# A change to a kernel

A Trainium2 kernel in Tile. Each change is traced through the code before it is run; then its result is given, and at the end why.

## The inputs

The reference program's inputs, by name, type and shape:

~~~text
x: float32 [2, 1024, 256]
ctx_1024: float32 [2, 77, 256]
mask_BxSxS2_ik1: int32 [2, 1024, 77]
L0_attn_Wq: float32 [256, 256]
L0_attn_Wk: float32 [256, 256]
L0_attn_Wv: float32 [256, 256]
L0_attn_rel_table: float32 [511, 16]
L0_attn_gamma: float32 [256]
L0_attn_beta: float32 [256]
L0_xattn_Wq: float32 [16, 256, 16]
L0_xattn_Wk: float32 [16, 256, 16]
L0_xattn_Wv: float32 [16, 256, 16]
L0_xattn_Wu: float32 [256, 256]
L0_xattn_bu: float32 [256]
L0_ffn_W1: float32 [8, 256, 1024]
L0_ffn_b1: float32 [8, 1024]
L0_ffn_W2: float32 [8, 1024, 256]
L0_ffn_b2: float32 [8, 256]
L0_ffn_gate_W: float32 [256, 8]
L0_ffn_shared_W: float32 [256, 256]
L0_ffn_shared_b: float32 [256]
L0_ffn_gamma: float32 [256]
L0_ffn_beta: float32 [256]
~~~

## The kernel

This version passes the check below. Parts that the changes do not touch are left out, as marked.

~~~python
from contextlib import ExitStack
import concourse.bass as bass
import concourse.tile as tile
from concourse import mybir
from concourse.masks import make_identity
from concourse._compat import with_exitstack
F32 = mybir.dt.float32
I32 = mybir.dt.int32
AF = mybir.ActivationFunctionType
ALU = mybir.AluOpType
AX = mybir.AxisListType
P = 128
B = 2
S = 1024
D = 256
H = 16
DH = 16
N = B * S
NT = N // P
QT = S // P
NG = 4
T2 = 77
E = 8
HID = 1024
NH = HID // P
LAG = 10
NP = (2 * N - E * P) // (2 * P)
NS = (2 * N + E * (P - 1)) // P
LEAST = 2 * N // P
NTE = NP + NS - 2 * NP
EB = N // P
FLAT = 510
M_TAB = 1016
@with_exitstack
def decoder_kernel(
# ... lines 36 to 52 left out
    f_b1: bass.AP,
    f_w2: bass.AP,
    f_b2: bass.AP,
    f_gate: bass.AP,
    f_sw: bass.AP,
# ... lines 58 to 61 left out
):
    nc = tc.nc
    const = ctx.enter_context(tc.tile_pool(name="const", bufs=1))
    small = ctx.enter_context(tc.tile_pool(name="small", bufs=4))
    work = ctx.enter_context(tc.tile_pool(name="work", bufs=2))
    psum = ExitStack()
    ctx.enter_context(psum)
    def banks(name, bufs):
        return psum.enter_context(tc.tile_pool(name=name, bufs=bufs, space=bass.MemoryType.PSUM))
    ring = banks("ring", 8)
    def one(name):
        return ring.tile([P, 512], F32, tag="one", name=name)
    by_dve, by_act = nc.vector.tensor_copy, nc.scalar.copy
    moments, tokens = {}, {}
    dram = ctx.enter_context(tc.tile_pool(name="dram", bufs=1, space=bass.MemoryType.DRAM))
    xnd = dram.tile([N, D], F32, name="xnd")
    pairs = dram.tile([2 * N, D], F32, name="pairs")
    xs = const.tile([P, NT, D], F32, name="xs")
    xf = x.rearrange("b s d -> (b s) d")
    outf = out.rearrange("b s d -> (b s) d")
    def load_x(c):
        nc.sync.dma_start(
            out=xs[:, 4 * c : 4 * c + 4, :],
            in_=xf[512 * c : 512 * c + 512, :].rearrange("(t p) d -> p t d", p=P),
        )
    def load_rows(src, name, cols, pool=const, eng=nc.scalar):
        t = pool.tile([P, 2, cols], F32, name=name)
        eng.dma_start(out=t, in_=src.rearrange("(kc p) f -> p kc f", p=P))
        return t
    def load_bcast(src, name, pool=const):
        t = pool.tile([P, D], F32, name=name)
        nc.sync.dma_start(out=t, in_=src.rearrange("(o d) -> o d", o=1).to_broadcast([P, D]))
        return t
    def load_heads(src, name, pool, eng):
        t = pool.tile([P, 2, H, DH], F32, name=name)
        for kc in range(2):
            eng.dma_start(
                out=t[:, kc, :, :], in_=src[:, kc * P : (kc + 1) * P, :].rearrange("h p k -> p h k")
            )
        return t.rearrange("p kc h k -> p kc (h k)")
    ident = const.tile([P, P], F32, name="ident")
    nhalf = const.tile([P, NT], F32, name="nhalf")
    xnT = const.tile([P, 2, N], F32, name="xnT")
    keep = ExitStack()
    kp = keep.enter_context(tc.tile_pool(name="keep", bufs=1))
    bias_o = kp.tile([P, B, QT, D], F32, name="bias_o")
    att = ExitStack()
    at1 = att.enter_context(tc.tile_pool(name="at1", bufs=1))
    at2 = att.enter_context(tc.tile_pool(name="at2", bufs=2))
    first = ExitStack()
    fst = first.enter_context(tc.tile_pool(name="fst", bufs=1))
    def norm_scale(mv, n, eps):
        r = small.tile([P, 4], F32, tag="rstd", name="rstd")
        nc.vector.tensor_scalar(r[:, :n], mv[:, :, 1], eps, None, ALU.add)
        nc.gpsimd.tensor_tensor(r[:, :n], r[:, :n], nhalf[:, :n], ALU.pow)
        return r
    def stats(src, n):
        st = small.tile([P, 4, 6], F32, tag="bnst", name="bnst")
        mv = small.tile([P, 4, 2], F32, tag="bnmv", name="bnmv")
        for t in range(n):
            nc.vector.bn_stats(st[:, t, :], src[:, t, :])
            nc.vector.bn_aggr(mv[:, t, :], st[:, t, :])
        return mv[:, :n, :]
    def measure(c, ts=range(4), src=None):
        if src is None:
            src = xs[:, 4 * c : 4 * c + 4, :]
        if c not in moments:
            moments[c] = (
                small.tile([P, 4, 6], F32, tag="bnst", name=f"bnst{c}"),
                small.tile([P, 4, 2], F32, tag="bnmv", name=f"bnmv{c}"),
            )
        st, mv = moments[c]
        for t in ts:
            nc.vector.bn_stats(st[:, t, :], src[:, t, :])
            nc.vector.bn_aggr(mv[:, t, :], st[:, t, :])
    def deviation(c, eps=1e-5):
        tokens[c] = norm_scale(moments[c][1], 4, eps)
    def offsets(c, live=None, dst=None):
        mv, r = moments.pop(c)[1], tokens[c]
        if live is not None:
            nc.vector.tensor_tensor(r[:, :4], r[:, :4], live, ALU.mult)
        off = small.tile([P, 4], F32, tag="off", name=f"off{c}")
        nc.vector.scalar_tensor_tensor(off, mv[:, :, 0], -1.0, r[:, :4], ALU.mult, ALU.mult)
        if dst is None:
            dst = work.tile([P, 4, D], F32, tag="xn", name="xn")
        tokens[c] = r, off, dst
    def scale(c, ts=range(4), src=None):
        r, off, xn = tokens[c]
        if src is None:
            src = xs[:, 4 * c : 4 * c + 4, :]
        for t in ts:
            nc.scalar.activation(
                xn[:, t, :], src[:, t, :], AF.Identity,
                bias=off[:, t : t + 1], scale=r[:, t : t + 1],
            )
    def turned(c, kc, copy):
        xn = tokens[c][2]
        pt = one("pxT")
        for t in range(4):
            nc.tensor.transpose(
                pt[:, t * P : (t + 1) * P], xn[:, t, kc * P : (kc + 1) * P], ident
            )
        copy(xnT[:, kc, 512 * c : 512 * c + 512], pt)
    def add_rows(c, row):
        src = xs[:, 4 * c : 4 * c + 4, :]
        nc.gpsimd.tensor_tensor(src, src, row.unsqueeze(1).to_broadcast([P, 4, D]), ALU.add)
    def affine_residual(o, dst, c, gamma, eps):
        mv = stats(o, 4)
        r = norm_scale(mv, 4, eps)
        for t in range(4):
            nc.vector.scalar_tensor_tensor(
                o[:, t, :], o[:, t, :], mv[:, t, 0:1], gamma, ALU.subtract, ALU.mult
            )
        for t in range(4):
            nc.vector.scalar_tensor_tensor(
                dst[:, t, :], o[:, t, :], r[:, t : t + 1], xs[:, 4 * c + t, :], ALU.mult, ALU.add
            )
    scrap = const.tile([P, 6048], F32, name="scrap")
    tab = scrap[:, :M_TAB]
    flat_of = at1.tile([P, 1], F32, name="flat_of")
    vaug = at1.tile([P, QT, H, 32, B], F32, name="vaug")
    own, extra, use = (
        [const.tile([P, 1], F32, name=f"{n}{i}") for i in range(2)] for n in ("own", "extra", "use")
    )
    shifts = [at1.tile([P, 4, NG, 32], F32, name=f"shift{i}") for i in range(2)]
    vx = const.tile([P, B, H, 2, DH], F32, name="vx")
    hsel = const.tile([P, 4], F32, name="hsel")
    wqk, raws = {}, {}
    ordered = tc.manual_schedule(
        engines={nc.tensor.engine, nc.vector.engine, nc.scalar.engine, nc.gpsimd.engine}
    )
    ordered.__enter__()
    make_identity(nc, ident)
    nc.gpsimd.memset(nhalf, -0.5)
    load_x(0)
    for name, src in (("wk", a_wk), ("wq", a_wq)):
        raws[name] = load_rows(src, f"{name}raw", D, fst)
    load_x(1)
    wv = load_rows(a_wv, "wv", D, fst, nc.sync)
    load_x(2)
    load_x(3)
    for a in range(8):
        nc.sync.dma_start(out=flat_of[16 * a : 16 * a + 16, :], in_=a_relT[:, FLAT : FLAT + 1])
    cx = fst.tile([P, B, D], F32, name="cx")
    for b in range(B):
        nc.sync.dma_start(out=cx[:T2, b, :], in_=context[b])
    cwk = load_heads(c_wk, "cwk", fst, nc.sync)
    cwv = load_heads(c_wv, "cwv", fst, nc.sync)
    mk = fst.tile([P, NT, T2], I32, name="mk")
    nc.sync.dma_start(out=mk, in_=mask.rearrange("b (t p) k -> p (b t) k", p=P))
    beta_a = load_bcast(a_beta, "beta_a")
    i32 = ident.rearrange("p (g r) -> p g r", r=32)
    for i in range(2):
        nc.vector.tensor_reduce(own[i], i32[:, :, DH * i : DH * i + DH], AX.XY, ALU.add)
        nc.vector.tensor_reduce(extra[i], i32[:, :, DH * (1 - i)], AX.X, ALU.add)
        nc.vector.tensor_tensor(use[i], own[i], extra[i], ALU.add)
    nc.vector.tensor_reduce(
        hsel, ident.rearrange("p (a j r) -> p j a r", a=2, j=4), AX.XY, ALU.add
    )
    nc.scalar.mul(hsel, hsel, 0.25)
# ... lines 222 to 233 left out
    def rest_of_loads():
        nc.vector.tensor_copy(tab[:, FLAT - 7 :], flat_of.to_broadcast([P, M_TAB - FLAT + 7]))
        for a in range(8):
            nc.sync.dma_start(
                out=tab[16 * a : 16 * a + 16, : FLAT + 1 - a], in_=a_relT[:, a : FLAT + 1]
            )
    def clear(kt):
        part = vaug[:, kt : kt + 2]
        for k in range(2):
            nc.gpsimd.memset(part[:, k, :, DH:, :], 0.0)
            nc.gpsimd.memset(part[:, k, :, DH, :], 1.0)
    def clear_rest():
        for m in shifts:
            nc.gpsimd.memset(m, 0.0)
        nc.gpsimd.memset(vx, 0.0)
    gamma_a = load_bcast(a_gamma, "gamma_a")
    bu = load_bcast(c_bu, "bu")
    fgw = const.tile([P, 2, E], F32, name="fgw")
    nc.sync.dma_start(out=fgw, in_=f_gate.rearrange("(kc p) f -> p kc f", p=P))
    cwq = load_heads(c_wq, "cwq", const, nc.sync)
    cwu = const.tile([P, 2, D], F32, name="cwu")
    nc.sync.dma_start(out=cwu, in_=c_wu.rearrange("(kc p) f -> p kc f", p=P))
    def scale_tokens(c):
        mv, r = moments.pop(c)[1], tokens[c]
        xn = work.tile([P, 4, D], F32, tag="xn", name="xn")
# ... lines 259 to 285 left out
    def add_values():
        nc.gpsimd.tensor_tensor(vsum, vaug[:, 0, :, 0:DH, :], vaug[:, 1, :, 0:DH, :], ALU.add)
        for kt in range(2, QT):
            nc.gpsimd.tensor_tensor(vsum, vsum, vaug[:, kt, :, 0:DH, :], ALU.add)
# ... lines 290 to 346 left out
    mb = const.tile([P, NT, T2], F32, name="mb")
    live = const.tile([P, NT], F32, name="live")
    cxT = fst.tile([P, 2, B, T2], F32, name="cxT")
    kbd = const.tile([P, 2, B, 4, T2], F32, name="kbd")
    def context_turn():
        pc = one("pc").rearrange("p (kc f) -> p kc f", kc=2)
        for kc in range(2):
            for b in range(B):
                nc.tensor.transpose(
                    pc[:, kc, b * T2 : (b + 1) * T2],
                    cx[:T2, b, kc * P : (kc + 1) * P],
                    ident[:T2, :T2],
                )
        nc.scalar.copy(cxT.rearrange("p kc b t -> p kc (b t)"), pc[:, :, : B * T2])
    def context_keys(G):
        pk = one("pk")
        for kc in range(2):
# ... lines 364 to 378 left out
        for kc in range(2):
# ... lines 380 to 391 left out
    def mask_bias():
        nc.gpsimd.tensor_scalar(mb, mk, 0, -1000000000.0, ALU.is_equal, ALU.mult)
    def find_live():
        nc.vector.tensor_reduce(live, mb, AX.X, ALU.max)
        nc.vector.tensor_scalar(live, live, 0.0, None, ALU.is_ge)
# ... lines 397 to 399 left out
    def project(w, name, j):
# ... lines 401 to 403 left out
        for kc in range(2):
# ... lines 405 to 416 left out
        for i in range(2):
            if j == 0:
                units[w, "k", i] = at2.tile([P, S], F32, tag=f"kT{i}", name=f"kT{i}_{w}")
# ... lines 420 to 424 left out
    def stream_a(n, hh):
        h, r = n // 8, n % 8
        b, g, qb = halves[h]
        if h not in largest:
            largest[h] = at2.tile([P, 4, 4, 2], F32, tag="mx", name=f"mx{h}", bufs=3)
        qt, kh = r // 2, r % 2
        s = one("sA")
        r0, q0 = 32 * hh, 512 * qb + P * qt
# ... lines 433 to 443 left out
    def find_shift(h):
        i = halves[h][1] % 2
        nc.vector.tensor_reduce(
            shifts[i][:, :, :, DH * (1 - i)], largest.pop(h), AX.X, ALU.max, negate=True
        )
    def shift_queries(h):
# ... lines 450 to 452 left out
        qh = at2.tile([P, 512], F32, tag="qB", name=f"qB{h}")
# ... lines 454 to 468 left out
    def stream_b(m, hh):
        h, kt = m // 8, m % 8
        b, g, qb = halves[h]
        r0 = 32 * hh
# ... lines 473 to 480 left out
        powers[m, hh] = atp.tile([P, 512], F32, tag="pt", name="pt")
        nc.scalar.activation(powers[m, hh], s, AF.Exp, scale=1.0 / 16.0)
    sums = {}
    def times_v(m, copy=by_act):
# ... lines 485 to 495 left out
        if kt == 0:
            sums[h] = atp.tile([P, 512], F32, tag="avs", name=f"avs{h}", bufs=2)
            copy(sums[h], av)
            return
        part = atp.tile([P, 512], F32, tag="part", name=f"part{m}", bufs=3)
        copy(part, av)
        nc.gpsimd.tensor_tensor(sums[h], sums[h], part, ALU.add)
    def collect(h):
        b, g, qb = halves[h]
        if (b, qb) not in outs:
            outs[b, qb] = kp.tile([P, 4, D], F32, tag="o", name=f"o{b}{qb}", bufs=2)
        o, avs = outs[b, qb], sums.pop(h)
        rs = small.tile([P, 4, 4], F32, tag="rs", name="rs")
# ... lines 509 to 527 left out
    acc = scrap[:, : NT * D].rearrange("p (t d) -> p t d", d=D)
    PTs, oTs = {}, {}
    def query(c, G, copy):
        pq = one("pq")
        for kc in range(2):
            nc.tensor.matmul(
                pq,
                lhsT=cwq[:, kc, P * G : P * G + P],
                rhs=xnT[:, kc, 512 * c : 512 * c + 512],
                start=(kc == 0),
                stop=(kc == 1),
            )
        copy(qxs[c % 2][:, G, :], pq)
# ... lines 541 to 556 left out
    def masked(i):
        st = sts[i % 4]
        off = mb[:, i, :].unsqueeze(1).to_broadcast([P, 4, T2])
        for k, s in enumerate(scored.pop(i)):
            nc.vector.tensor_tensor(
                st[:, 4 * k : 4 * k + 4, :], s.rearrange("p (j t) -> p j t", t=T2), off, ALU.add
            )
        maxima[i] = small.tile([P, H], F32, tag="cm", name="cm")
        nc.vector.tensor_reduce(maxima[i], st, AX.X, ALU.max)
    def less(i):
        st, cm = sts[i % 4], maxima.pop(i)
        nc.gpsimd.tensor_tensor(st, st, cm.unsqueeze(2).to_broadcast([P, H, T2]), ALU.subtract)
    def exps(i):
        nc.scalar.activation(sts[i % 4], sts[i % 4], AF.Exp)
    def sums_of(i):
        maxima[i] = small.tile([P, H], F32, tag="cs", name="cs")
        nc.vector.tensor_reduce(maxima[i], sts[i % 4], AX.X, ALU.add)
        nc.vector.reciprocal(maxima[i], maxima[i])
    def shares(i):
        st, cs = sts[i % 4], maxima.pop(i)
        nc.gpsimd.tensor_tensor(st, st, cs.unsqueeze(2).to_broadcast([P, H, T2]), ALU.mult)
    def turn(i):
        c, t = i // 4, i % 4
        if c not in PTs:
            PTs[c] = cr2.tile([P, H, 512], F32, tag="PT", name=f"PT{c}")
        st = sts[i % 4]
        for k in range(4):
            pp = one("ppT").rearrange("p (h f) -> p h f", f=P)
            for h in range(4):
                nc.tensor.transpose(pp[:T2, h, :], st[:, 4 * k + h, :], ident)
            nc.scalar.copy(PTs[c][:T2, 4 * k : 4 * k + 4, P * t : P * t + P], pp[:T2, :, :])
    def attend(c, G):
        b, PT = c // 2, PTs[c]
        if c not in oTs:
            oTs[c] = cr2.tile([P, 2, 512], F32, tag="oT", name=f"oT{c}")
# ... lines 592 to 616 left out
    def alive(c):
        return live[:, 4 * c : 4 * c + 4]
    def norm(c):
        scale(c)
        nc.sync.dma_start(
            out=xnd[512 * c : 512 * c + 512, :].rearrange("(t p) d -> p t d", p=P),
            in_=tokens[c][2],
        )
# ... lines 625 to 640 left out
    def choose(g):
        t0, t1 = groups[g]
        ts = slice(t0, t1)
        shape = [P, t1 - t0, E]
        lg = logits[:, ts, :]
        cand = cr1.tile([P, NT // 2, E], F32, tag="cand", name="cand")[:, : t1 - t0, :]
        for i in range(2):
            top, hot = tops[:, i, ts], hots[:, i, ts, :]
            best = cr1.tile([P, NT // 2], F32, tag="best", name="best")[:, : t1 - t0]
# ... lines 650 to 663 left out
    def earlier_than(g):
        t1 = groups[g][0]
        nc.vector.tensor_reduce(
            earlier, taken[:, :t1, :].rearrange("p t e -> p e t"), AX.X, ALU.add
        )
    def rank_of(g):
        t0, t1 = groups[g]
        n = t1 - t0
        prk = one("prk")[:, : n * E].rearrange("p (t e) -> p t e", e=E)
        parts = [(before, taken[:, t0:t1, :], 0)]
# ... lines 674 to 684 left out
    def place(g):
        t0, t1 = groups[g]
        prk = ranked.pop(g)
        n, ts = t1 - t0, slice(t0, t1)
        at = cr1.tile([P, NT // 2, E], F32, tag="at", name="at")[:, :n, :]
        nc.vector.tensor_tensor(at, prk, lane.unsqueeze(1).to_broadcast([P, n, E]), ALU.add)
        sel = cr1.tile([P, 2, NT // 2, E], F32, tag="sel", name="sel")[:, :, :n, :]
# ... lines 692 to 694 left out
        slot = cr1.tile([P, 2 * n], F32, tag=f"slot{n}", name="slot", bufs=2)
# ... lines 696 to 698 left out
        slot_i = cr1.tile([P, 2 * n], I32, tag=f"slot_i{n}", name="slot_i", bufs=2)
        part_i = cr1.tile([P, 2, 2 * n], I32, tag=f"part_i{n}", name="part_i", bufs=2)
        part = rt.tile([P, 2, 2 * n], F32, name=f"part{t0}")
# ... lines 702 to 706 left out
    def hots_of(c, i):
        part, t = placed[max(c - 1, 0)], 4 if c == 1 else 0
        if c not in hot:
            if c == 3:
                hot[c] = last_col, scrap[:, 4096:5120].rearrange("p (j f) -> p j f", j=8)
            else:
                hot[c] = tuple(cr1.tile([P, 8, P], F32, tag=n, name=n) for n in ("col", "row"))
# ... lines 714 to 727 left out
    def invert(c):
        col, row = hot[c]
        pin = inverted[c] = one("pin")[:, :P]
        for j in range(8):
            nc.tensor.matmul(
                pin, lhsT=col[:, j, :], rhs=row[:, j, :], start=(j == 0), stop=(j == 7)
            )
    def filled(c):
        if c == 0:
            nc.vector.tensor_copy(places, inverted[c])
        else:
            nc.vector.tensor_tensor(places, places, inverted[c], ALU.add)
# ... lines 740 to 795 left out
        def on(job, *args):
            return lambda: job(outs[divmod(c, 2)], *args)
        def half(o, u, other, op):
            o2 = o[:, 2 * u : 2 * u + 2, :]
            nc.gpsimd.tensor_tensor(*other(o2, u), op)
        def times_gamma(o2, u):
            return o2, o2, gamma_a.unsqueeze(1).to_broadcast([P, 2, D])
        def plus_x(o2, u):
            x2 = xs[:, 4 * c + 2 * u : 4 * c + 2 * u + 2, :]
            return x2, x2, o2
# ... lines 806 to 840 left out
    for n in range(steps + 1):
# ... lines 842 to 845 left out
        if n == 9:
            first.close()
            atp = att.enter_context(tc.tile_pool(name="atp", bufs=12))
# ... lines 849 to 864 left out
    def out_of(h):
        b, g, qb = halves[h]
        return 2 * b + qb, outs[b, qb]
    def o_stats(h):
        c, o = out_of(h)
        measure(("o", c), range(4), o)
    def o_dev(h):
        deviation(("o", out_of(h)[0]), 1e-3)
    def o_gamma(h):
        c, o = out_of(h)
        mv = moments.pop(("o", c))[1]
        for t in range(4):
            nc.vector.scalar_tensor_tensor(
                o[:, t, :], o[:, t, :], mv[:, t, 0:1], gamma_a, ALU.subtract, ALU.mult
            )
    def o_add(h):
        c, o = out_of(h)
        r = tokens.pop(("o", c))
        for t in range(4):
            x1 = xs[:, 4 * c + t, :]
            nc.vector.scalar_tensor_tensor(x1, o[:, t, :], r[:, t : t + 1], x1, ALU.mult, ALU.add)
    def exps_b(m):
        for stream, hh in turns:
            if stream == "b":
                stream_b(m, hh)
    by = by_act, by_dve
# ... lines 891 to 950 left out
    rt = ctx.enter_context(tc.tile_pool(name="rt", bufs=1))
    fsw = load_rows(f_sw, "fsw", D, rt, nc.sync)
    fsb = load_bcast(f_sb, "fsb", rt)
    b1 = rt.tile([E, HID], F32, name="b1")
    nc.sync.dma_start(out=b1, in_=f_b1)
    logits = rt.tile([P, NT, E], F32, name="logits")
    hots = rt.tile([P, 2, NT, E], F32, name="hots")
    tops = rt.tile([P, 2, NT], F32, name="tops")
    taken = rt.tile([P, NT, E], F32, name="taken")
    earlier = rt.tile([P, E], F32, name="earlier")
    places = rt.tile([P, P], F32, name="places")
    nta = rt.tile([P, 2, 4 + E], F32, name="nta")
    ntb = rt.tile([P, 2, 4 + E], F32, name="ntb")
    twos = rt.tile([P, 1 + E], F32, name="twos")
    share2 = rt.tile([P, E + 1], F32, name="share2")
    last_col = rt.tile([P, 8, P], F32, name="last_col")
    def number(name, pattern, base, mult, shape):
        i = rt.tile(shape, I32, name=f"{name}_i")
        f = rt.tile(shape, F32, name=name)
        def fill():
            nc.gpsimd.iota(i, pattern=pattern, base=base, channel_multiplier=mult)
            nc.gpsimd.tensor_copy(f, i)
        constants.append(fill)
        return f
    constants = []
    ones = rt.tile([P, P], F32, name="ones")
    before = rt.tile([P, P], F32, name="before")
    euler = rt.tile([P, NT], F32, name="euler")
    def triangle():
        nc.gpsimd.affine_select(
            out=before, in_=ones, compare_op=ALU.is_gt, fill=0.0, base=0,
            pattern=[[1, P]], channel_multiplier=-1,
        )
    def zeros():
        nc.gpsimd.memset(euler, 2.718281828459045)
        for t in (nta, ntb, twos, share2):
            nc.gpsimd.memset(t, 0.0)
    rank = number("rank", [[-1, E]], E, 0, [P, E])
    iota_p = number("iota_p", [[1, P]], 0, 0, [P, P])
    row_no = number("row_no", [[0, 1]], 0, 1, [P, 1])
    lane = number("lane", [[N, E]], 0, 0, [P, E])
    thresh = number("thresh", [[P, EB]], 0, 0, [P, EB])
    slot_no = number("slot_no", [[1, NS]], 0, 0, [P, NS])
    pair_no = number("pair_no", [[N, 2], [P, NT]], 1, 1, [P, 2, NT])
    constants += [lambda: nc.gpsimd.memset(ones, 1.0), triangle, zeros]
    crossing = ExitStack()
    cr2 = crossing.enter_context(tc.tile_pool(name="cr2", bufs=2))
    cr1 = crossing.enter_context(tc.tile_pool(name="cr1", bufs=2))
    sts.append(cr2.tile([P, H, T2], F32, name="st3", bufs=1))
    filled_to = rt.tile([P, E, EB], F32, name="filled_to")
    spare = rt.tile([P, 2, E], F32, name="spare")
    ends = rt.tile([P, E], F32, name="ends")
    past = rt.tile([P, NTE, E], F32, name="past")
    over = rt.tile([P, NTE, E], F32, name="over")
    skipped = rt.tile([P, NTE], F32, name="skipped")
    column = rt.tile([P, NS], F32, name="column")
    pick = rt.tile([P, NS], F32, name="pick")
    owner = rt.tile([P, NTE], F32, name="owner")
    owner_i = rt.tile([P, NTE], I32, name="owner_i")
    count_i = rt.tile([P, 1], I32, name="count_i")
    pair = rt.tile([P, NS], F32, name="pair")
    to_row = rt.tile([P, NS], I32, name="to_row")
    from_row = rt.tile([P, NS], I32, name="from_row")
    mine = rt.tile([E, NTE], F32, name="mine")
    b1s = rt.tile([P, NTE, NH], F32, name="b1s")
    held, weights = {}, {}
    def totals():
        pcn = held["pcn"] = one("pcn")[:, :E]
        for k, rhs in enumerate([earlier] + [taken[:, t, :] for t in range(*groups[2])]):
            nc.tensor.matmul(pcn, lhsT=ones, rhs=rhs, start=(k == 0), stop=(k == 4))
    def owners():
        nc.vector.tensor_tensor(
            filled_to,
            held["pcn"].unsqueeze(2).to_broadcast([P, E, EB]),
            thresh.unsqueeze(1).to_broadcast([P, E, EB]),
            ALU.is_gt,
        )
        nc.vector.tensor_reduce(nta[:, 0, 4:], filled_to, AX.X, ALU.add)
        nc.vector.tensor_reduce(nta[:, 1, 4:], filled_to[:, :, 1::2], AX.X, ALU.add)
        nc.vector.tensor_scalar(spare[:, 1, :], nta[:, 0, 4:], -1.0, float(EB), ALU.mult, ALU.add)
        src, dst = nta, ntb
        for k in (1, 2, 4):
# ... lines 1033 to 1036 left out
        nc.vector.tensor_scalar(
            twos[:, 1:], src[:, 1, 4:], 2.0, float(2 * NP), ALU.mult, ALU.min
        )
        nc.vector.tensor_tensor(ends, src[:, 0, 4:], twos[:, 1:], ALU.subtract)
        nc.vector.tensor_tensor(share2[:, :E], twos[:, 1:], twos[:, :E], ALU.subtract)
        for ts, to, no in (
            (slice(0, NP), twos[:, 1:], slot_no[:, 0 : 2 * NP : 2]),
            (slice(NP, NTE), ends, slot_no[:, : NTE - NP]),
        ):
            shape = [P, ts.stop - ts.start, E]
            nc.vector.tensor_tensor(
                past[:, ts, :],
                to.unsqueeze(1).to_broadcast(shape),
                no.unsqueeze(2).to_broadcast(shape),
                ALU.is_le,
            )
        nc.vector.tensor_reduce(owner, past, AX.X, ALU.add)
        nc.vector.tensor_scalar(owner, owner, float(E - 1), None, ALU.min)
        nc.vector.tensor_copy(owner_i, owner)
        nc.vector.tensor_scalar(
            spare[:, 0, :], share2[:, :E], -1.0, float(EB), ALU.mult, ALU.add
        )
        nc.vector.tensor_tensor(spare[:, 1, :], spare[:, 1, :], share2[:, 1:], ALU.add)
        for k, ts in enumerate((slice(0, NP), slice(NP, NTE))):
            nc.vector.tensor_tensor(
                over[:, ts, :],
                past[:, ts, :],
                spare[:, k, :].unsqueeze(1).to_broadcast([P, ts.stop - ts.start, E]),
                ALU.mult,
            )
        nc.vector.tensor_reduce(skipped, over, AX.X, ALU.add)
        nc.vector.tensor_tensor(
            column[:, : 2 * NP].rearrange("p (i k) -> p i k", k=2),
            slot_no[:, : 2 * NP].rearrange("p (i k) -> p i k", k=2),
            skipped[:, :NP].unsqueeze(2).to_broadcast([P, NP, 2]),
            ALU.add,
        )
# ... lines 1074 to 1076 left out
        )
        nc.vector.tensor_scalar(pick, column, row_no[:, 0:1], None, ALU.is_equal)
        nc.vector.tensor_copy(count_i, ends[:, E - 1 : E])
    def pick_columns():
        held["ppk"] = one("ppk")[:, :NS]
        nc.tensor.matmul(held["ppk"], lhsT=places, rhs=pick, start=True, stop=True)
    def rows():
        ppk = held["ppk"]
        nc.vector.tensor_scalar(pair, ppk, 0.0, float(2 * N + 1), ALU.is_equal, ALU.mult)
        nc.vector.scalar_tensor_tensor(pair, pair, -1.0, ppk, ALU.add, ALU.add)
        nc.vector.tensor_copy(to_row, pair)
        nc.vector.tensor_scalar(from_row, to_row, N - 1, None, ALU.bitwise_and)
    def biases():
        nc.vector.tensor_scalar(mine, owner[:E, :], row_no[:E, 0:1], None, ALU.is_equal)
        pb1 = one("pb1")[:, : NTE * NH].rearrange("p (i h) -> p i h", h=NH)
        for h in range(NH):
            nc.tensor.matmul(
                pb1[:, :, h], lhsT=b1[:, h * P : (h + 1) * P], rhs=mine, start=True, stop=True
            )
        nc.vector.tensor_copy(b1s, pb1)
    work_of.update(
        constant=lambda k: constants[k](),
        turn=turn,
        attend=attend,
        output=output,
        stats=lambda c, u: measure(c, (2 * u, 2 * u + 1)),
        dev=deviation,
        off=offsets,
        norm=norm,
        flip=lambda c, kc, e: turned(c, kc, by[e]),
# ... lines 1107 to 1120 left out
    )
    todo.pop(0)
    while todo[0] != "weights":
        name, *args = todo.pop(0).split(":")
        work_of[name](*map(int, args))
    crossing.close()
    wmoe = ctx.enter_context(tc.tile_pool(name="wmoe", bufs=1))
    w1s = [wmoe.tile([P, 2, HID], F32, name=f"w1_{k}") for k in range(3)]
    w2s = [wmoe.tile([P, NH, D], F32, name=f"w2_{k}") for k in range(3)]
    with tc.tile_pool(name="ff1", bufs=1) as ff1, ExitStack() as later:
        b2s = [ff1.tile([P, D], F32, name=f"b2_{k}") for k in range(3)]
        gamma_f = load_bcast(f_gamma, "gamma_f")
        beta_f = load_bcast(f_beta, "beta_f")
        def fetch_weights(i):
            e = nc.sync.value_load(owner_i[0:1, i : i + 1], min_val=0, max_val=E - 1)
            w1, w2, b2 = w1s[i % 3], w2s[i % 3], b2s[i % 3]
            nc.sync.dma_start(
                out=w1, in_=f_w1[bass.ds(e, 1)].rearrange("o (kc p) f -> p (o kc) f", p=P)
            )
            nc.sync.dma_start(
                out=w2, in_=f_w2[bass.ds(e, 1)].rearrange("o (hc p) f -> p (o hc) f", p=P)
            )
            nc.sync.dma_start(out=b2, in_=f_b2[bass.ds(e, 1)].to_broadcast([P, D]))
            return w1, (w2, b2)
        weights = {i: fetch_weights(i) for i in range(2)}
        for name, *args in (word.split(":") for word in todo[1:]):
            work_of[name](*map(int, args))
        ordered.__exit__(None, None, None)
        psum.close()
        ps2, ps1 = banks("ps2", 3), banks("ps1", 2)
        def big(name):
            return ps2.tile([P, 2, 512], F32, tag="big", name=name)
        def two(name):
            return ps1.tile([P, 512], F32, tag="one", name=name)
        wts = ff1.tile([P, 2, NT], F32, name="wts")
        def weigh():
            w0, w1 = wts[:, 0, :], wts[:, 1, :]
            nc.vector.tensor_tensor(w1, tops[:, 1, :], tops[:, 0, :], ALU.subtract)
            nc.gpsimd.tensor_tensor(w1, euler, w1, ALU.pow)
            nc.vector.tensor_scalar(w0, w1, 1.0, None, ALU.add)
            nc.vector.reciprocal(w0, w0)
            nc.vector.tensor_tensor(w1, w1, w0, ALU.mult)
        def finish_shared(c):
            a4 = acc[:, 4 * c : 4 * c + 4, :]
            nc.gpsimd.tensor_tensor(a4, a4, fsb.unsqueeze(1).to_broadcast([P, 4, D]), ALU.add)
            with tc.issue_after(hidden[c + 1].ins):
                nc.scalar.activation(a4, a4, AF.Gelu)
            nc.vector.tensor_scalar(a4, a4, 0.5, None, ALU.mult)
        ff2 = later.enter_context(tc.tile_pool(name="ff2", bufs=1))
        xgs = [ff2.tile([P, 2, D], F32, name=f"xg_{k}") for k in range(3)]
        xgTs = [ff2.tile([P, 2, 2 * P], F32, name=f"xgT_{k}") for k in range(2)]
        hTs = [ff2.tile([P, NH, 2 * P], F32, name=f"hT_{k}") for k in range(2)]
        ys = [ff2.tile([P, 2, D], F32, name=f"y_{k}") for k in range(2)]
        fetched, hidden = {}, {}
        def blocks(i):
            return [2 * i, 2 * i + 1] if i < NP else [NP + i]
        def fetch(i):
            w1, w2b2 = weights.pop(i) if i in weights else fetch_weights(i)
            xg = xgs[i % 3]
            for s, k in enumerate(blocks(i)):
                fetched[i] = nc.gpsimd.indirect_dma_start(
                    out=xg[:, s, :],
                    out_offset=None,
                    in_=xnd[:, :],
                    in_offset=bass.IndirectOffsetOnAxis(
                        ap=from_row[:, k : k + 1], axis=0
                    ),
                )
            return w1, w2b2, xg
        def first_layer(i, w1, xg):
            n = len(blocks(i))
            cols = n * P
            px = two("px")[:, : 2 * cols].rearrange("p (kc f) -> p kc f", kc=2)
            for kc in range(2):
                for s in range(n):
                    nc.tensor.transpose(
                        px[:, kc, s * P : (s + 1) * P], xg[:, s, kc * P : (kc + 1) * P], ident
                    )
            xgT, hT = xgTs[i % 2][:, :, :cols], hTs[i % 2][:, :, :cols]
            nc.vector.tensor_copy(xgT, px)
            group = 8 // n
            for hc in range(NH):
                if hc % group == 0:
                    ph = big("ph").rearrange("p a (h f) -> p (a h) f", f=cols)
                for kc in range(2):
                    nc.tensor.matmul(
                        ph[:, hc % group, :],
                        lhsT=w1[:, kc, hc * P : (hc + 1) * P],
                        rhs=xgT[:, kc, :],
                        start=(kc == 0),
                        stop=(kc == 1),
                    )
                hidden[i] = nc.scalar.activation(
                    hT[:, hc, :], ph[:, hc % group, :], AF.Gelu, bias=b1s[:, i, hc : hc + 1]
                )
            return hT
        def second_layer(i, w2b2, hT):
            w2, b2 = w2b2
            po = two("po2").rearrange("p (s f) -> p s f", s=2)
            y = ys[i % 2]
            n = len(blocks(i))
            for s in range(n):
                for hc in range(NH):
                    nc.tensor.matmul(
                        po[:, s, :],
                        lhsT=hT[:, hc, s * P : (s + 1) * P],
                        rhs=w2[:, hc, :],
                        start=(hc == 0),
                        stop=(hc == NH - 1),
                    )
            nc.vector.tensor_tensor(
                y[:, :n, :], po[:, :n, :], b2.unsqueeze(1).to_broadcast([P, n, D]), ALU.add
            )
            for s, k in enumerate(blocks(i)):
                nc.gpsimd.indirect_dma_start(
                    out=pairs[:, :],
                    out_offset=bass.IndirectOffsetOnAxis(ap=to_row[:, k : k + 1], axis=0),
                    in_=y[:, s, :],
                    in_offset=None,
                    bounds_check=2 * N - 1,
                    oob_is_err=False,
                )
        def tiles(todo, last, got, behind):
            for i in range(*todo):
                w1, w2, xg = got.pop(i)
                hT = first_layer(i, w1, xg)
                if behind is not None:
                    second_layer(*behind)
                if i + 2 < last:
                    got[i + 2] = fetch(i + 2)
                    if i in asides:
                        with tc.issue_after(fetched[i + 2].ins):
                            asides.pop(i)()
                behind = (i, w2, hT)
            return behind
        always = NP + LEAST - 2 * NP
        got = {0: fetch(0), 1: fetch(1)}
        asides = {9: weigh}
        for c in range(4):
            asides[1 + c] = lambda c=c: finish_shared(c)
            asides[5 + c] = lambda c=c: add_rows(c, beta_f)
        behind = tiles((0, 2), always + 2, got, None)
        behind = tiles((2, always), always + 2, got, behind)
        count = nc.values_load(count_i[0:1, 0:1], min_val=always - NP, max_val=NTE - NP)
        def rest(upto):
            second_layer(*tiles((always, upto), upto, dict(got), behind))
        with ExitStack() as otherwise:
            for upto in range(always + 2, NTE + 1):
                if upto == NTE:
                    rest(upto)
                else:
                    with tc.If(count <= upto - NP) as cmp:
                        rest(upto)
                    otherwise.enter_context(cmp.Else())
        land = [w.rearrange("p a f -> p (a f)") for w in w1s + w2s]
        yts = {}
        for c in range(4):
            for i in range(2):
                yt = land[c][:, 4 * D * i : 4 * D * (i + 1)].rearrange("p (t d) -> p t d", d=D)
                r0 = N * i + 512 * c
                (nc.sync, nc.scalar)[i].dma_start(
                    out=yt, in_=pairs[r0 : r0 + 512, :].rearrange("(t p) d -> p t d", p=P)
                )
                yts[c, i] = yt
        for c in range(4):
            a4 = acc[:, 4 * c : 4 * c + 4, :]
            for t in range(4):
                for i in range(2):
                    nc.vector.scalar_tensor_tensor(
                        a4[:, t, :], yts[c, i][:, t, :], wts[:, i, 4 * c + t : 4 * c + t + 1],
                        a4[:, t, :], ALU.mult, ALU.add,
                    )
            if c == 3:
                affine_residual(a4, a4, c, gamma_f, 1e-5)
            else:
                mv = stats(a4, 4)
                r = norm_scale(mv, 4, 1e-5)
                off = small.tile([P, 4], F32, tag="off", name="off")
                nc.vector.scalar_tensor_tensor(
                    off, mv[:, :, 0], -1.0, r[:, :4], ALU.mult, ALU.mult
                )
                for t in range(4):
                    nc.scalar.activation(
                        a4[:, t, :], a4[:, t, :], AF.Identity,
                        bias=off[:, t : t + 1], scale=r[:, t : t + 1],
                    )
                nc.gpsimd.tensor_tensor(
                    a4, a4, gamma_f.unsqueeze(1).to_broadcast([P, 4, D]), ALU.mult
                )
                nc.gpsimd.tensor_tensor(a4, a4, xs[:, 4 * c : 4 * c + 4, :], ALU.add)
            nc.sync.dma_start(
                out=outf[512 * c : 512 * c + 512, :].rearrange("(t p) d -> p t d", p=P), in_=a4
            )
_INS = [
    "x", "ctx_1024", "mask_BxSxS2_ik1", "L0_attn_Wq", "L0_attn_Wk", "L0_attn_Wv",
    "L0_attn_rel_table", "L0_attn_gamma", "L0_attn_beta", "L0_xattn_Wq", "L0_xattn_Wk",
# ... lines 1317 to 1320 left out
def kernel(**inputs):
# ... lines 1322 to 1325 left out
    from concourse.bass_utils import run_bass_kernel_spmd as _run
    nc = _bacc.Bacc("TRN2", target_bir_lowering=False, num_devices=1)
    arrays, args = {}, []
    for name in _INS:
# ... lines 1330 to 1334 left out
        args.append(
            nc.dram_tensor(
# ... lines 1337 to 1339 left out
    args.append(nc.dram_tensor("out_0_dram", (B, S, D), F32, kind="ExternalOutput").ap())
    with _tile.TileContext(nc) as tc:
        decoder_kernel(tc, *args)
    r = _run(nc, [arrays], core_ids=[0])
    return r.results[0]["out_0_dram"]
~~~

## The check

Each version is built for the chip and then run in the instruction-level simulator with its race detector on. The run must end, and the outputs must be finite and agree with the reference within bounds. A version can fail by a data race, a semaphore race, a deadlock, NaN or inf, wrong values, a read of memory that it has not written, or a refusal by the build. The simulator fills memory that was never written with NaN and refuses most reads of bytes that still belong to an earlier tile. Tile gives a tile its slot at its first write; tiles of one tag take their slots in the order in which the code first writes them, while other ready work may be reordered; a deadlock over slots is found when the kernel is built.

## Change 1, to the kernel above

~~~diff
--- before.py
+++ after.py
@@ -75,6 +75,7 @@
     moments, tokens = {}, {}
     dram = ctx.enter_context(tc.tile_pool(name="dram", bufs=1, space=bass.MemoryType.DRAM))
     xnd = dram.tile([N, D], F32, name="xnd")
+    landed = dram.tile([1, 2, 1], F32, name="landed")
     pairs = dram.tile([2 * N, D], F32, name="pairs")
     xs = const.tile([P, NT, D], F32, name="xs")
     xf = x.rearrange("b s d -> (b s) d")
@@ -176,7 +177,7 @@
             nc.vector.scalar_tensor_tensor(
                 dst[:, t, :], o[:, t, :], r[:, t : t + 1], xs[:, 4 * c + t, :], ALU.mult, ALU.add
             )
-    scrap = const.tile([P, 6048], F32, name="scrap")
+    scrap = const.tile([P, 6144], F32, name="scrap")
     tab = scrap[:, :M_TAB]
     flat_of = at1.tile([P, 1], F32, name="flat_of")
     vaug = at1.tile([P, QT, H, 32, B], F32, name="vaug")
@@ -991,7 +992,7 @@
     lane = number("lane", [[N, E]], 0, 0, [P, E])
     thresh = number("thresh", [[P, EB]], 0, 0, [P, EB])
     slot_no = number("slot_no", [[1, NS]], 0, 0, [P, NS])
-    pair_no = number("pair_no", [[N, 2], [P, NT]], 1, 1, [P, 2, NT])
+    pair_no = number("pair_no", [[N, 2], [P, NT]], 2 * N, 1, [P, 2, NT])
     constants += [lambda: nc.gpsimd.memset(ones, 1.0), triangle, zeros]
     crossing = ExitStack()
     cr2 = crossing.enter_context(tc.tile_pool(name="cr2", bufs=2))
@@ -1008,7 +1009,7 @@
     owner = rt.tile([P, NTE], F32, name="owner")
     owner_i = rt.tile([P, NTE], I32, name="owner_i")
     count_i = rt.tile([P, 1], I32, name="count_i")
-    pair = rt.tile([P, NS], F32, name="pair")
+    pair = rt.tile([P, NS], I32, name="pair")
     to_row = rt.tile([P, NS], I32, name="to_row")
     from_row = rt.tile([P, NS], I32, name="from_row")
     mine = rt.tile([E, NTE], F32, name="mine")
@@ -1081,11 +1082,9 @@
         held["ppk"] = one("ppk")[:, :NS]
         nc.tensor.matmul(held["ppk"], lhsT=places, rhs=pick, start=True, stop=True)
     def rows():
-        ppk = held["ppk"]
-        nc.vector.tensor_scalar(pair, ppk, 0.0, float(2 * N + 1), ALU.is_equal, ALU.mult)
-        nc.vector.scalar_tensor_tensor(pair, pair, -1.0, ppk, ALU.add, ALU.add)
-        nc.vector.tensor_copy(to_row, pair)
-        nc.vector.tensor_scalar(from_row, to_row, N - 1, None, ALU.bitwise_and)
+        nc.vector.tensor_copy(pair, held["ppk"])
+        nc.vector.tensor_scalar(from_row, pair, N - 1, None, ALU.bitwise_and)
+        nc.vector.tensor_scalar(to_row, pair, 2 * N, None, ALU.bitwise_xor)
     def biases():
         nc.vector.tensor_scalar(mine, owner[:E, :], row_no[:E, 0:1], None, ALU.is_equal)
         pb1 = one("pb1")[:, : NTE * NH].rearrange("p (i h) -> p i h", h=NH)
@@ -1127,22 +1126,30 @@
     wmoe = ctx.enter_context(tc.tile_pool(name="wmoe", bufs=1))
     w1s = [wmoe.tile([P, 2, HID], F32, name=f"w1_{k}") for k in range(3)]
     w2s = [wmoe.tile([P, NH, D], F32, name=f"w2_{k}") for k in range(3)]
+    spot = xnT.rearrange("p kc n -> p (kc n)")
+    w1s.append(spot[:, :N].rearrange("p (kc f) -> p kc f", kc=2))
+    w2s.append(spot[:, N:].rearrange("p (hc f) -> p hc f", hc=NH))
     with tc.tile_pool(name="ff1", bufs=1) as ff1, ExitStack() as later:
-        b2s = [ff1.tile([P, D], F32, name=f"b2_{k}") for k in range(3)]
+        b2s = [ff1.tile([P, D], F32, name=f"b2_{k}") for k in range(4)]
         gamma_f = load_bcast(f_gamma, "gamma_f")
         beta_f = load_bcast(f_beta, "beta_f")
-        def fetch_weights(i):
+        def fetch_weights(i, parts=2):
             e = nc.sync.value_load(owner_i[0:1, i : i + 1], min_val=0, max_val=E - 1)
-            w1, w2, b2 = w1s[i % 3], w2s[i % 3], b2s[i % 3]
+            w1, w2, b2 = w1s[i % 4], w2s[i % 4], b2s[i % 4]
             nc.sync.dma_start(
                 out=w1, in_=f_w1[bass.ds(e, 1)].rearrange("o (kc p) f -> p (o kc) f", p=P)
             )
-            nc.sync.dma_start(
-                out=w2, in_=f_w2[bass.ds(e, 1)].rearrange("o (hc p) f -> p (o hc) f", p=P)
-            )
-            nc.sync.dma_start(out=b2, in_=f_b2[bass.ds(e, 1)].to_broadcast([P, D]))
+            def second():
+                nc.sync.dma_start(
+                    out=w2, in_=f_w2[bass.ds(e, 1)].rearrange("o (hc p) f -> p (o hc) f", p=P)
+                )
+                nc.sync.dma_start(out=b2, in_=f_b2[bass.ds(e, 1)].to_broadcast([P, D]))
+            if parts == 1:
+                return w1, (w2, b2), second
+            second()
             return w1, (w2, b2)
-        weights = {i: fetch_weights(i) for i in range(2)}
+        *first_set, second_of_0 = fetch_weights(0, 1)
+        weights = {0: tuple(first_set)}
         for name, *args in (word.split(":") for word in todo[1:]):
             work_of[name](*map(int, args))
         ordered.__exit__(None, None, None)
@@ -1166,6 +1173,24 @@
             with tc.issue_after(hidden[c + 1].ins):
                 nc.scalar.activation(a4, a4, AF.Gelu)
             nc.vector.tensor_scalar(a4, a4, 0.5, None, ALU.mult)
+        diag = [
+            scrap[:, NT * D :].rearrange("p (t f) -> p t f", f=P),
+            [
+                work.tile([P, 8, P], F32, tag="xn", name=f"diag{k}")[:, t, :]
+                for k in range(2)
+                for t in range(8)
+            ],
+        ]
+        def weight(i, t):
+            return diag[0][:, t, :] if i == 0 else diag[1][t]
+        made = []
+        def spread(c):
+            made[:] = [None]
+            for t in range(4 * c, 4 * c + 4):
+                for i in range(2):
+                    made[0] = nc.vector.tensor_scalar(
+                        weight(i, t), ident, wts[:, i, t : t + 1], None, ALU.mult
+                    )
         ff2 = later.enter_context(tc.tile_pool(name="ff2", bufs=1))
         xgs = [ff2.tile([P, 2, D], F32, name=f"xg_{k}") for k in range(3)]
         xgTs = [ff2.tile([P, 2, 2 * P], F32, name=f"xgT_{k}") for k in range(2)]
@@ -1175,7 +1200,6 @@
         def blocks(i):
             return [2 * i, 2 * i + 1] if i < NP else [NP + i]
         def fetch(i):
-            w1, w2b2 = weights.pop(i) if i in weights else fetch_weights(i)
             xg = xgs[i % 3]
             for s, k in enumerate(blocks(i)):
                 fetched[i] = nc.gpsimd.indirect_dma_start(
@@ -1186,7 +1210,7 @@
                         ap=from_row[:, k : k + 1], axis=0
                     ),
                 )
-            return w1, w2b2, xg
+            return xg
         def first_layer(i, w1, xg):
             n = len(blocks(i))
             cols = n * P
@@ -1197,7 +1221,11 @@
                         px[:, kc, s * P : (s + 1) * P], xg[:, s, kc * P : (kc + 1) * P], ident
                     )
             xgT, hT = xgTs[i % 2][:, :, :cols], hTs[i % 2][:, :, :cols]
-            nc.vector.tensor_copy(xgT, px)
+            if made:
+                with tc.issue_after(made.pop().ins):
+                    nc.vector.tensor_copy(xgT, px)
+            else:
+                nc.vector.tensor_copy(xgT, px)
             group = 8 // n
             for hc in range(NH):
                 if hc % group == 0:
@@ -1242,10 +1270,12 @@
                 )
         def tiles(todo, last, got, behind):
             for i in range(*todo):
-                w1, w2, xg = got.pop(i)
-                hT = first_layer(i, w1, xg)
+                w1, w2 = weights[i]
+                hT = first_layer(i, w1, got.pop(i))
                 if behind is not None:
                     second_layer(*behind)
+                if i + 3 < last:
+                    weights[i + 3] = fetch_weights(i + 3)
                 if i + 2 < last:
                     got[i + 2] = fetch(i + 2)
                     if i in asides:
@@ -1254,16 +1284,28 @@
                 behind = (i, w2, hT)
             return behind
         always = NP + LEAST - 2 * NP
-        got = {0: fetch(0), 1: fetch(1)}
+        got = {0: fetch(0)}
+        gate_in = nc.sync.dma_start(out=landed, in_=xgs[0][0:1, :, 0:1])
+        got[1] = fetch(1)
+        with tc.issue_after(gate_in.ins):
+            second_of_0()
+            weights[1] = fetch_weights(1)
+            weights[2] = fetch_weights(2)
         asides = {9: weigh}
         for c in range(4):
             asides[1 + c] = lambda c=c: finish_shared(c)
             asides[5 + c] = lambda c=c: add_rows(c, beta_f)
+            asides[10 + c] = lambda c=c: spread(c)
         behind = tiles((0, 2), always + 2, got, None)
         behind = tiles((2, always), always + 2, got, behind)
         count = nc.values_load(count_i[0:1, 0:1], min_val=always - NP, max_val=NTE - NP)
         def rest(upto):
+            kept = dict(weights)
+            if always + 2 < upto:
+                weights[always + 2] = fetch_weights(always + 2)
             second_layer(*tiles((always, upto), upto, dict(got), behind))
+            weights.clear()
+            weights.update(kept)
         with ExitStack() as otherwise:
             for upto in range(always + 2, NTE + 1):
                 if upto == NTE:
@@ -1272,45 +1314,105 @@
                     with tc.If(count <= upto - NP) as cmp:
                         rest(upto)
                     otherwise.enter_context(cmp.Else())
-        land = [w.rearrange("p a f -> p (a f)") for w in w1s + w2s]
-        yts = {}
-        for c in range(4):
-            for i in range(2):
-                yt = land[c][:, 4 * D * i : 4 * D * (i + 1)].rearrange("p (t d) -> p t d", d=D)
-                r0 = N * i + 512 * c
-                (nc.sync, nc.scalar)[i].dma_start(
-                    out=yt, in_=pairs[r0 : r0 + 512, :].rearrange("(t p) d -> p t d", p=P)
-                )
-                yts[c, i] = yt
-        for c in range(4):
-            a4 = acc[:, 4 * c : 4 * c + 4, :]
-            for t in range(4):
+        summed, yts, stats_of, offs = {}, {}, {}, {}
+        engines = {nc.tensor.engine, nc.vector.engine, nc.scalar.engine, nc.gpsimd.engine}
+        with tc.manual_schedule(engines=engines):
+            for c in range(4):
+                halves_of = big("sum") if c < 3 else None
+                for u in range(2):
+                    summed[c, u] = halves_of[:, u, :] if c < 3 else two("sum")
+            for c in range(4):
                 for i in range(2):
-                    nc.vector.scalar_tensor_tensor(
-                        a4[:, t, :], yts[c, i][:, t, :], wts[:, i, 4 * c + t : 4 * c + t + 1],
-                        a4[:, t, :], ALU.mult, ALU.add,
+                    yt = w1s[c][:, i, :].rearrange("p (t d) -> p t d", d=D)
+                    r0 = N * i + 512 * c
+                    (nc.sync, nc.scalar)[i].dma_start(
+                        out=yt, in_=pairs[r0 : r0 + 512, :].rearrange("(t p) d -> p t d", p=P)
                     )
-            if c == 3:
-                affine_residual(a4, a4, c, gamma_f, 1e-5)
-            else:
-                mv = stats(a4, 4)
-                r = norm_scale(mv, 4, 1e-5)
-                off = small.tile([P, 4], F32, tag="off", name="off")
+                    yts[c, i] = yt
+            def rows_of(c, u):
+                return acc[:, 4 * c + 2 * u : 4 * c + 2 * u + 2, :].rearrange("p t d -> p (t d)")
+            def add_up(c):
+                for u in range(2):
+                    for t in range(2):
+                        for i in range(2):
+                            nc.tensor.matmul(
+                                summed[c, u][:, D * t : D * t + D],
+                                lhsT=weight(i, 4 * c + 2 * u + t), rhs=yts[c, i][:, 2 * u + t, :],
+                                start=(c < 2 and i == 0), stop=(i == 1 and (c < 2 or t == 1)),
+                            )
+            def add_shared(c):
+                for u in range(2):
+                    rows_u = rows_of(c, u)
+                    nc.vector.tensor_tensor(rows_u, rows_u, summed[c, u], ALU.add)
+            def source(c, t):
+                if c < 2:
+                    return acc[:, 4 * c + t, :]
+                return summed[c, t // 2][:, D * (t % 2) : D * (t % 2) + D]
+            def measured(c):
+                st = small.tile([P, 4, 6], F32, tag="bnst", name="bnst")
+                mv = small.tile([P, 4, 2], F32, tag="bnmv", name="bnmv")
+                for t in range(4):
+                    nc.vector.bn_stats(st[:, t, :], source(c, t))
+                    nc.vector.bn_aggr(mv[:, t, :], st[:, t, :])
+                stats_of[c] = mv, norm_scale(mv, 4, 1e-5)
+            def shifted_by(c):
+                mv, r = stats_of[c]
+                off = offs[c] = small.tile([P, 4], F32, tag="off", name="off")
                 nc.vector.scalar_tensor_tensor(
                     off, mv[:, :, 0], -1.0, r[:, :4], ALU.mult, ALU.mult
                 )
                 for t in range(4):
                     nc.scalar.activation(
-                        a4[:, t, :], a4[:, t, :], AF.Identity,
+                        acc[:, 4 * c + t, :], source(c, t), AF.Identity,
                         bias=off[:, t : t + 1], scale=r[:, t : t + 1],
                     )
-                nc.gpsimd.tensor_tensor(
-                    a4, a4, gamma_f.unsqueeze(1).to_broadcast([P, 4, D]), ALU.mult
-                )
-                nc.gpsimd.tensor_tensor(a4, a4, xs[:, 4 * c : 4 * c + 4, :], ALU.add)
-            nc.sync.dma_start(
-                out=outf[512 * c : 512 * c + 512, :].rearrange("(t p) d -> p t d", p=P), in_=a4
-            )
+            def put(c, ts=slice(0, 4)):
+                t0, t1 = 4 * c + ts.start, 4 * c + ts.stop
+                nc.sync.dma_start(
+                    out=outf[P * t0 : P * t1, :].rearrange("(t p) d -> p t d", p=P),
+                    in_=acc[:, t0:t1, :],
+                )
+            def times_gamma_f(c, eng):
+                a4 = acc[:, 4 * c : 4 * c + 4, :]
+                eng.tensor_tensor(a4, a4, gamma_f.unsqueeze(1).to_broadcast([P, 4, D]), ALU.mult)
+            def plus_tokens(c):
+                a4 = acc[:, 4 * c : 4 * c + 4, :]
+                nc.vector.tensor_tensor(a4, a4, xs[:, 4 * c : 4 * c + 4, :], ALU.add)
+                put(c)
+            for c in (2, 3):
+                for u in range(2):
+                    nc.tensor.matmul(
+                        summed[c, u], lhsT=ident, rhs=rows_of(c, u), start=True, stop=False
+                    )
+            for c in range(4):
+                add_up(c)
+            add_shared(0)
+            measured(0)
+            add_shared(1)
+            shifted_by(0)
+            measured(1)
+            times_gamma_f(0, nc.gpsimd)
+            measured(2)
+            shifted_by(1)
+            plus_tokens(0)
+            times_gamma_f(1, nc.gpsimd)
+            measured(3)
+            shifted_by(2)
+            mv, r = stats_of[3]
+            for t in range(4):
+                nc.vector.scalar_tensor_tensor(
+                    acc[:, 12 + t, :], source(3, t), mv[:, t, 0:1], gamma_f, ALU.subtract, ALU.mult
+                )
+            plus_tokens(1)
+            times_gamma_f(2, nc.vector)
+            plus_tokens(2)
+            for t in range(4):
+                nc.vector.scalar_tensor_tensor(
+                    acc[:, 12 + t, :], acc[:, 12 + t, :], r[:, t : t + 1], xs[:, 12 + t, :],
+                    ALU.mult, ALU.add,
+                )
+                if t % 2:
+                    put(3, slice(t - 1, t + 1))
 _INS = [
     "x", "ctx_1024", "mask_BxSxS2_ik1", "L0_attn_Wq", "L0_attn_Wk", "L0_attn_Wv",
     "L0_attn_rel_table", "L0_attn_gamma", "L0_attn_beta", "L0_xattn_Wq", "L0_xattn_Wk",
~~~

### Trace

1. Hunks in order.
- `landed`: a DRAM tile [1, 2, 1].
- `scrap`: 6048 to 6144 columns.
- `pair_no`: base 1 to 2N. `pair` becomes I32. `rows()` now uses copy, and, xor.
- `w1s[3]`, `w2s[3]` are views of `xnT`. `b2s` has 4 tiles, and `fetch_weights` rotates by 4 and can be split.
- `diag`: one part in `scrap[:, NT * D :]`, the other in `work` tiles of tag `xn`. `weight` and `spread` are added, and `made` orders the `xgT` copy.
- `fetch` no longer loads weights. `tiles` loads i+3, and `landed` gates the early loads.
- `asides[10..13]` call `spread`, and `rest` saves and restores `weights`.
- The tail is a manual schedule, with PSUM sums by diagonal matmuls from `big` and `two`.

2. Constants. N = 2048, NT = 16, NP = (4096-1024)/256 = 12, NS = 5112/128 = 39, NTE = 12+39-24 = 27, always = 12+32-24 = 20. The first loops have last = 22.

3. Do the new row numbers decode? A filled place holds 4096 + k, with k from 0 to 4095. `from_row` is (4096+k) & 2047 = k mod 2048, and `to_row` is the xor with 4096, which gives k. An empty place holds 0: `from_row` is 0, and `to_row` is 4096, above `bounds_check=2 * N - 1`, so it is dropped. The old code gave k and 4096 too. Values up to 8191 are exact in fp32, and the Trainium skill says bitwise operations pass raw bits, so I32 in and out are exact. The multiplication by `pair_no` lies in left-out `hots_of`, and nothing is concluded from it. The arithmetic closes.

4. Are the weight sets present when used? Set 0 comes from `first_set` and `second_of_0`; sets 1 and 2 come after the gate. Trip i=0 loads 3 into slot 3 (`xnT`), i=1 loads 4 into slot 0 after `first_layer(1)` and `second_layer(0)`, so the last readers of slot 0 are already traced. A middle trip, i=10, loads 13 into slot 1, whose last user was set 9; `second_layer(9)` runs just before. Trip i=18 loads 21; i=19 loads none. In `rest(22)` nothing more is needed. In `rest(27)`, 22 is loaded first into slot 2; set 18 was last read by `second_layer(18)` in trip 19. Then i=20 loads 23 into slot 3 after `second_layer(19)`. Every index to 26 is covered. Both `spot` halves have 2048 columns, matching [2, 1024] and [8, 256]. This closes.

5. The gate: `out=landed` is [1, 2, 1] and `xgs[0][0:1, :, 0:1]` is [1, 2, 1]. It is traced after `fetch(0)` and both blocks of that fetch write the columns read. It needs `from_row` only, through the gather. The edge from the weight loads runs on the sync engine towards an earlier instruction, so no cycle arises there.

6. `diag[0]` is `scrap[:, 4096:6144]`, 2048 columns, which is 16 by 128. It lies beyond `acc`, which ends at 4096. The row hots of c == 3 at 4096:5120 were read by `invert` long before. Writer `weight(0, t)` and reader `lhsT=weight(i, ...)` name the same slices. This closes.

7. `diag[1]`: which tiles are made? The code is
`work.tile([P, 8, P], F32, tag="xn", name=f"diag{k}")[:, t, :]` `for k in range(2)` `for t in range(8)`.
The call stands in the element expression, under both loops. It is evaluated 16 times, not twice. Each call makes a new tile of 4096 bytes per partition; the equal name does not join them, as `name="xn"` is used for many distinct tiles. So `diag[1][0]` to `diag[1][15]` are 16 tiles of tag `xn`, in a pool `work` with `bufs=2`.

8. Do these 16 lives overlap? Each tile's writer is `spread`, and its reader is the `add_up` matmul with `i == 1`. At i=10, `i + 2 < last` holds (12 < 22), and `asides.pop(10)()` calls `spread(0)`. It writes in order (t=0,i=0), (0,1), (1,0), (1,1), (2,0), (2,1), (3,0), (3,1). Assume both `xn` slots are free of the old token tiles. `diag[1][0]` takes slot 0 and `diag[1][1]` slot 1. The write of `diag[1][2]` needs a third slot, which is free only when every accessor of `diag[1][0]` is done. That accessor is the matmul of `add_up(0)`, u=0, t=0, i=1.

9. Could that matmul run early? Its `rhs` is `yts[0, 1]`, loaded from `pairs[2048:2560]`. `pairs` is written by the indirect stores in `second_layer` with `out=pairs[:, :]`, for every tile i, including those in the `If` blocks. The load also lands in `w1s[0]`, read by the last `first_layer` of that slot. So the matmul follows all expert tiles.

10. Could the third `spread` write simply be delayed to the tail? `made[0]` holds the last instruction of `spread(0)`, the write of `diag[1][3]`. At i=11, `made` is non-empty, so `with tc.issue_after(made.pop().ins): nc.vector.tensor_copy(xgT, px)` puts the copy of tile 11 behind that write on VectorE. The matmuls of tile 11 read that `xgT`, `second_layer(11)` reads their result, its store writes `pairs`, and `yts[0, 1]` follows. The cycle is: write of `diag[1][2]` or `diag[1][3]` waits for a slot; slot waits for `add_up(0)`; `add_up(0)` waits for `pairs`; `pairs` waits for tile 11; tile 11's copy waits for the write of `diag[1][3]`. No reordering breaks it. The edge settles it.

11. Remaining places. PSUM in the tail: `ps2` has 3 tiles of 2 banks and `ps1` has 2 of 1, 8 in all; three `big` for c<3 and two `two` for c=3 fit. For c < 2, a start on the second half of a bank clears bits only, and the first half's group is already finished. For c ≥ 2, the identity matmul starts the whole bank and later ones accumulate. GpSimd touches only `acc` and `gamma_f` there, never PSUM. Each VectorE add has at most one PSUM input. `b2s` adds 1 KiB and `scrap` 384 bytes; the total cannot be formed from the printed lines.

12. Weighing. The row encoding, four-way weight rotation and PSUM sums close. The sixteen live `xn` tiles in two slots form a cycle through `spread(0)`, the `xgT` copy of tile 11, `pairs` and `add_up(0)`. It holds on every schedule and is met when the kernel is built, before any value is computed. The forecast is a deadlock over slots.

Verdict before the run: it deadlocks (chance of passing: 3 in 100).

### Result

The version deadlocked.

~~~text
DeadlockException: Deadlock detected!
Tile diag0_7238 (needed by I-8116, InstTensorScalarPtr from kernel.py::1191) is waiting for a slot of tag 'xn' of pool 'work' (bufs=2); all of that tag's slots are held by diag0_7236, diag0_7237.
If the tiles on a line above must be live at the same time, raise bufs= for their tag or give some of them another tag.
  line 1443, in kernel: with _tile.TileContext(nc) as tc:
~~~

## Trying a fix

Steps 7 to 10 found this: `diag0_7238` is the third tile of tag `xn`, the write at line 1191 is the one in `spread`, and `diag0_7236` and `diag0_7237` hold both slots (bufs=2). The repair makes one tile per k, two in all, and lets the sixteen entries be slices of them.

~~~diff
--- before.py
+++ after.py
@@ -1176,12 +1176,8 @@
         diag = [
             scrap[:, NT * D :].rearrange("p (t f) -> p t f", f=P),
-            [
-                work.tile([P, 8, P], F32, tag="xn", name=f"diag{k}")[:, t, :]
-                for k in range(2)
-                for t in range(8)
-            ],
+            [work.tile([P, 8, P], F32, tag="xn", name=f"diag{k}") for k in range(2)],
         ]
         def weight(i, t):
-            return diag[0][:, t, :] if i == 0 else diag[1][t]
+            return diag[0][:, t, :] if i == 0 else diag[1][t // 8][:, t % 8, :]
         made = []
         def spread(c):
~~~

Two tiles of 4096 bytes per partition now fill the two `xn` slots, and t // 8 with t % 8 names each of the sixteen squares once, so no third slot is asked for. No space is added. The risk is a fault that the deadlock hid: the gate's order, or the PSUM sums of the tail. The trace closed these two, so passing is likely. Chance of passing: 85 in 100.

The patched version passed the check.

The run confirms that two `xn` tiles suffice and that no later fault in the check was hidden; the patched version was not run on a chip. The patch cures the fault: all sixteen diagonal blocks remain, with no ordering edge added and nothing of the change given up. One wording of the cause is wrong: "the third tile of tag `xn`" is the third `diag` tile, since `offsets` makes `xn` tiles earlier.

## Why change 1 failed

The deciding rule, from the message and the stated slot behaviour: tiles of one tag share `bufs` slots, and a slot returns after its tile's last accessor. Each evaluation of `work.tile(...)` makes a tile of its own, whatever its name. Before the change the tail multiplied by `wts` directly, so no `xn` tile had to stay live from the expert loop into the tail.

On a chip. The build stops while the instructions are being ordered, so no program exists and nothing reaches a chip.

The trace in hindsight. Steps 7 to 10 decided it.

Two statements are false. Step 5, "It needs `from_row` only, through the gather": the gather also reads `in_=xnd[:, :]`. Step 11, "GpSimd touches only `acc` and `gamma_f` there": `measured` calls `norm_scale`, whose `nc.gpsimd.tensor_tensor` works on `r` and `nhalf`; these are SBUF too, so the PSUM conclusion stands.

Step 8 assumed both `xn` slots free of token tiles; the message confirms it by naming two `diag` tiles as holders. Step 6's "long before" rests on the left-out order of `todo`. Step 3 leaves `hots_of` open, and step 11 leaves the SBUF total open. The patched version passed, so the check met no second fault there.

To carry over. When a change builds tiles inside a comprehension, count how often the `tile()` call itself runs and compare the tiles live together with `bufs` of the tag. Then follow the first held tile's last reader to see whether it depends on work queued behind the blocked write.
